# A change to a kernel

A Trainium2 kernel in raw Bass. Each change is traced through the code before it is run; then its result is given, and at the end why.

## The inputs

The reference program's inputs, by name, type and shape:

~~~text
x: float32 [100000, 64]
src: int32 [25000]
dst: int32 [25000]
edge_attr_3: float32 [25000, 3]
edge_weight: float32 [25000]
L0_gnn_w_proj: float32 [4, 64, 64]
L0_gnn_radial_score: float32 [4, 64]
L0_gnn_tangential_score: float32 [4, 64]
L0_gnn_radial_distance_scale: float32 []
L0_gnn_w_out: float32 [64, 64]
L1_gnn_nb_W: float32 [3, 64, 64]
L1_gnn_nb_b: float32 [3, 64]
L1_gnn_self_W: float32 [3, 64, 64]
L1_gnn_self_b: float32 [3, 64]
L1_gnn_att1_W: float32 [3, 128, 64]
L1_gnn_att1_b: float32 [3, 64]
L1_gnn_att2_W: float32 [3, 64, 1]
L1_gnn_att2_b: float32 [3, 1]
~~~

## The kernel

This version passes the check below. Parts that the changes do not touch are left out, as marked.

~~~python
from contextlib import ExitStack
import numpy as np
import concourse.bass as bass
from concourse import mybir
F32 = mybir.dt.float32
BF16 = mybir.dt.bfloat16
I32 = mybir.dt.int32
ALU = mybir.AluOpType
ACT = mybir.ActivationFunctionType
AX = mybir.AxisListType
ds = bass.ds
P = 128
N, F = 100000, 64
E = 25000
HEADS, LAYERS = 4, 3
H8 = 2 * HEADS
GAMMA, ZETA = -0.45, 1.05
LN_EPS = 1e-5
TE = 126
T = 200
HT = T // 2
SLOTS = T * TE
C = 4
# ... lines 24 to 33 stand in the diff
HALF = N // 2
COLS = 98
OFFSET = 1 << 23
FLIP = -2147483648 + 32767
NOWHERE = 2.0e6
FAR = 1.0e6
T1 = 196
# ... lines 41 to 48 left out
HUGE = 3.4028234663852886e38
HC = 16
KC = 13
TS16 = HC * KC
SCAN = KC * TE
RW = 8
DCH = 96
DEPTH = 6
# ... lines 57 to 63 stand in the diff
TAILP = (N - P * RW * DCH) // (2 * RW)
assert P * RW * DCH + 2 * RW * TAILP == N
def build(nc, a, out):
    ctx = ExitStack()
    with ctx:
        def sb(name, shape, dt=F32):
            return ctx.enter_context(nc.sbuf_tensor(name, shape, dt))
# ... lines 71 to 77 left out
        rowe_d = dram("row_of_edge", (1, T * P), BF16)
        dstf_d = dram("dst_float", (SORT, 1))
        run_d = dram("run_flags", (1, TS16 * TE + 1), BF16)
        same0_d = dram("same_as_before0", (1, T * 128 + 128), BF16)
# ... lines 82 to 90 left out
        big = sb("big", [P, T, ROWF])
        big1, big2, LG = big[:, :, 0:F], big[:, :, F + H8:ROWF], big[:, :, F:F + H8]
        regs = sb("regs", [P, T * F])
        den = sb("den", [P, 9 * RW * F + 192])
        flat_big = big[:, :, :].rearrange("p t f -> p (t f)")
        b1, b2 = flat_big[:, 0:T * F], flat_big[:, T * F:2 * T * F]
        dX, dC, dQ = [[den[:, k * 512:(k + 1) * 512].rearrange("p (r f) -> p r f", f=F) for k in ks]
                      for ks in (range(DEPTH), (DEPTH, DEPTH), range(DEPTH + 1, DEPTH + 3))]
        dstat = sb("dstat", [P, 2, 3, RW])
        KA, KB = b1[:, 0:512], b1[:, 512:1024]
        NI = b1[:, 1024:1536].bitcast(I32)
# ... lines 102 to 120 left out
        NXr = b2[0:RB1, 2000:2258]
        EX, EXr = b2[0:RB1, 2300:2556], b2[0:RB1, 2600:2856]
        NP, EP = b2[0:RB1, 2900:3158], b2[0:RB1, 3200:3456]
        SC, SN = b2[0:RB1, 3500:3756], b2[0:RB1, 3800:4056]
        FULL = b2[0:RB1, 4060:4061]
        N48 = b2[0:RB1, 4061:4062]
        SMB = b2[0:RB1, 4100:4228].bitcast(BF16)
        PIX = [b2[0:RB1, 4300 + k * RB1:4300 + (k + 1) * RB1] for k in range(2)]
        PADZ = b1[0:3, 9700:9700 + PADS // 6].bitcast(BF16)
        HM = b2[0:RB1, 8996:8998]
        T2 = b2[0:RB1, 9000:9256]
        EQ = [b2[0:RB1, 9300 + k * 256:9556 + k * 256] for k in range(2)]
        STEPM = b2[0:RB1, 9820:9820 + RB1]
        scat_i = [sb(f"scat_i{o}", [P, n_], I32) for o, n_ in enumerate((T, T1))]
# ... lines 135 to 138 left out
        stepn = b2[:, 1700:1956].bitcast(I32)
# ... lines 140 to 146 left out
        own0, far0 = [Gf[:, k * T:(k + 1) * T].bitcast(I32) for k in range(2)]
        wz = Gf[:, 2 * T:4 * T].rearrange("p (t r) -> p t r", r=2)
        col_e = Gf[:, 4 * T:5 * T]
        w_e = b2[:, 8300:8300 + SW]
        wr = b2[:, 10600:10600 + SW]
        DSTC = b2[:, 10000:10000 + 2 * SW]
        EHR = b2[0:HT, 4500:4628].bitcast(BF16).rearrange("r (q j) -> r q j", j=128)
        PAY = b2[:, 4700:4700 + T].bitcast(I32)
        GR = regs[:, 0:DEEP * 8 * F].rearrange("p (r c d f) -> p r c d f", c=C, d=2, f=F)
        GE = [[regs[:, 6600 + (2 * k + h) * 256:6856 + (2 * k + h) * 256].bitcast(BF16) for h in range(2)] for k in range(2)]
        EIDS = [regs[:, 7624 + k * 256:7880 + k * 256].bitcast(BF16) for k in range(2)]
        SQH = [[regs[:, 8136 + (2 * k + h) * 256:8392 + (2 * k + h) * 256].bitcast(BF16) for h in range(2)] for k in range(2)]
        LT = regs[:, 9160:9160 + 588].bitcast(BF16).rearrange("p (h k j) -> p h k j", h=2, k=3)
        PICK0 = [regs[:, 9760 + k * COLS:9760 + (k + 1) * COLS] for k in range(2 * C)]
        SRCF = late[:, 2 * T:2 * T + 4 * C]
# ... lines 162 to 174 stand in the diff
        PICKD = [regs[:, 9040 + k * COLS:9040 + (k + 1) * COLS] for k in range(C)]
        LTD = regs[:, 11200:11200 + 2 * COLS].bitcast(BF16).rearrange("p (h k j) -> p h k j", h=2, k=2)
        EPH = late[0:RB1, 0:P].bitcast(BF16)
        EPI = late[0:RB1, P:P + 256].bitcast(I32)
        SQn = den[:, 0:SCAN]
        SAME = regs[:, 1024:1024 + SCAN // 2 + 1].bitcast(BF16)[:, 0:SCAN + 1]
        NEG = regs[:, 3160:3160 + SCAN + 1]
        SL = regs[:, 6320:6320 + SCAN]
        SP_ = regs[:, 9480:9480 + SCAN]
        ccol = sb("ccol", [P, 8])
        carr = den[0:1, 2400:3168]
        FULLR = den[0:1, 2000:2000 + P]
        far = b1.rearrange("p (u f) -> p u f", f=F)[:, 0:T1, :]
        ownT = b2[:, 0:SL1 // 2]
        sameB = regs[:, 0:SL1 // 4 + 1].bitcast(BF16)
        eX = [regs[:, 6400 + k * 512:6912 + k * 512].rearrange("p (r f) -> p r f", f=F) for k in range(DEPTH)]
        SQR = [regs[0:RB1, 6400 + k * 512:6912 + k * 512] for k in range(2)]
        GEQ = [regs[0:RB1, 7424 + k * 256:7680 + k * 256].bitcast(BF16) for k in range(2)]
        PICKS = [regs[:, 7936 + k * 256:8192 + k * 256] for k in range(C)]
        RISE = regs[0:RB1, 8960:9345].bitcast(BF16)
        TAB = regs[:, 9500:9884].bitcast(BF16).rearrange("p (k j) -> p k j", k=3)
        LR = [[regs[:, 6400 + b * 768 + n_ * 256:6656 + b * 768 + n_ * 256].rearrange("p (k f) -> p k f", f=F) for n_ in range(3)] for b in range(2)]
        LR.append([t_.rearrange("p c d f -> p (c d) f") for t_ in (G[:, 0, 2:4], G[:, 1, 2:4], XC[:, 0, 2:4])])
        wb = regs[:, 9900:10668].rearrange("p (k l f) -> p k l f", k=2, l=LAYERS)
        at1 = regs[:, 10668:11436].rearrange("p (k l f) -> p k l f", k=2, l=LAYERS)
        at2 = regs[:, 11436:11874].rearrange("p (l f) -> p l f", l=LAYERS)
        QI = [regs[:, 11880 + k * T1:11880 + (k + 1) * T1].bitcast(I32) for k in range(3)]
        far_r = regs[:, 12468:12468 + T1]
        ER = regs[0:RB1, 12670:12798].bitcast(BF16).rearrange("r (q j) -> r q j", q=2)
        FT = [den[:, b * 256:(b + 1) * 256] for b in range(2)]
        F12 = [den[:, 512 + b * 512:1024 + b * 512] for b in range(2)]
        HH = [den[:, 1536 + b * 256:1792 + b * 256] for b in range(2)]
# ... lines 207 to 209 left out
        PICK = [den[:, 1024 + k * 256:1280 + k * 256] for k in range(C)]
        Z = [den[:, 2048 + b * 256:2304 + b * 256].rearrange("p (k f) -> p k f", f=F) for b in range(2)]
        REST, QROW = den[0:RB1, 2816:3072], den[0:RB1, 3072:3328]
        MR, PF, PB_, MT, DEGR = [den[0:RB1, 2560 + k * 256:2816 + k * 256] for k in range(5)]
        B1, B2, CARF, CARB = [den[0:1, 3840 + k * 100:3840 + k * 100 + RB1] for k in range(4)]
        X2 = den[0:1, 4240:4242]
        SUM = [G[:, b, 0:2].rearrange("p c d f -> p (c d) f") for b in range(2)]
        link, linkR, full, A1, A2r = [sb(n_, [1, RB1]) for n_ in ("link", "linkR", "full", "both_full", "both_fullR")]
# ... lines 218 to 224 left out
        row_of = sb("row_of", [P, 1])
        one_c = sb("one_c", [P, 1])
        perm1 = VAL1[:, :].bitcast(I32)
        rise = sb("rise", [RB1, 256])
        starts = sb("starts", [RB1, 1])
        smr = sb("smr", [RB1, 257])
# ... lines 231 to 240 stand in the diff
        rscale = sb("rscale", [P, 1])
        wT = b1[0:F, 11100:11100 + 512]
        ident = sb("ident", [P, P])
        eps_c = sb("eps_c", [P, 1])
        bank = [ctx.enter_context(nc.psum_tensor(f"bank{i}", [P, 512], F32)) for i in range(8)]
        rowstat = bank[7][:, 0:4 * RW].rearrange("p (k s r) -> p k s r", k=2, r=RW)
        s = {}
        def signal(name):
            if name not in s:
                s[name] = sem(name)
            return s[name]
# ... lines 252 to 258 left out
        def flat8(t_, b):
            return t_[:, b].rearrange("p c d f -> p (c d f)")
        def pair_major(t_):
            return t_[:, 0:T1].rearrange("p (c h q) -> p q h c", q=2, h=2)
        def by_pair(t_):
            return t_.rearrange("p (q h) f -> p q h f", h=2)
        def by_half(t_):
            return t_.rearrange("p (h q) f -> p q h f", h=2)
        def early(c):
            return isinstance(c, int) and c < 2
        def tiles(c, shift=0):
            return slice(c * C + shift, c * C + shift + C) if isinstance(c, int) else ds(c * C + shift, C)
        def one(c, k):
            return slice(c * C + k, c * C + k + 1) if isinstance(c, int) else ds(c * C + k, 1)
        def bc(ap, n):
            return ap.unsqueeze(len(ap.shape)).broadcast_to([*ap.shape, n])
# ... lines 275 to 282 left out
        RUN_A, RUN_B, RUN_C = [(name, ids) for name, ids in zip("abc", RUN_IDS)]
        def lane(tag, c):
            if tag is RUN_A:
                return ("a0", (c + 1) // 2) if c == 0 or c % 2 else ("a1", c // 2 - 1)
            return ("a0", NCH + c + (len(RUN_B[1]) if tag is RUN_C else 0))
# ... lines 288 to 305 left out
        def run_first(v, tag, c):
            n, (X_, C_, _, st), (name, i) = run_parts(tag, c), run_buf(tag, c), lane(tag, c)
# ... lines 308 to 311 left out
        def run_second(v, tag, c):
            n, (_, _, Q_, st), (name, i) = run_parts(tag, c), run_buf(tag, c), lane(tag, c)
            v.wait_ge(signal(f"{name}_sq"), i + 1)
            v.tensor_reduce(st[0:n, 1], Q_[0:n], AX.X, ALU.add).then_inc(signal(f"{name}_var"), 1)
        def run_third(v, tag, c):
            n, (X_, C_, _, st), (name, i) = run_parts(tag, c), run_buf(tag, c), lane(tag, c)
            v.wait_ge(signal(f"{name}_std"), i + 1)
            v.reciprocal(run_scale(tag, c)[0:n], st[0:n, 2])
            v.drain()
            if tag is RUN_A:
                v.scalar_tensor_tensor(C_[0:n], centred(c)[0:n], 0.0, bc(st[0:n, 2], F), ALU.max, ALU.mult).then_inc(signal("dn_free"), 1)
# ... lines 323 to 326 left out
        def run_square(s_, tag, c):
            n, (X_, C_, Q_, st), (name, i) = run_parts(tag, c), run_buf(tag, c), lane(tag, c)
# ... lines 329 to 334 left out
        def run_root(s_, tag, c):
            n, (X_, C_, _, st), (name, i) = run_parts(tag, c), run_buf(tag, c), lane(tag, c)
            s_.wait_ge(signal(f"{name}_var"), i + 1)
            s_.activation(st[0:n, 2], st[0:n, 1], ACT.Sqrt, bias=eps_c[0:n, :], scale=1.0 / F).then_inc(signal(f"{name}_std"), 1)
        def centred(d):
            return bank[(3, 6)[d % 2]][:, :].rearrange("p (r f) -> p r f", f=F)
        def dense_turn(pe, d):
# ... lines 342 to 344 left out
            for q in range(4):
                ins = pe.transpose(bank[(2, 7)[d % 2]][:, q * P:(q + 1) * P], run_rows(RUN_A, d)[:, 2 * q:2 * q + 2, :].rearrange("p r f -> p (r f)"), ident[:, :])
# ... lines 347 to 375 left out
        def run_sp(sp, tag, src, dst):
# ... lines 377 to 382 left out
            run_stored(sp, tag)
        def run_stored(eng, tag):
            n = len(tag[1])
            for c in range(n - DEPTH, n):
                eng.wait_ge(signal(f"da_out{c % DEPTH}"), run_need(tag, c))
# ... lines 388 to 406 left out
        def look_sp(sp, e):
            if e < NCH:
                if e >= 2:
                    sp.wait_ge(signal("look_hot"), e - 1)
                sp.dma_start(EIDS[e % 2], rowe_d[:, C * P * e:C * P * (e + 1)].broadcast_to([P, C * P])).then_inc(signal(f"q_in{e % 2}"), 16)
# ... lines 412 to 423 left out
        def look_pe(pe, e):
            if e < NCH:
# ... lines 426 to 429 left out
                for k in range(C):
                    o_ = bank[4 + k // 2][:, (k % 2) * 2 * COLS:(k % 2 + 1) * 2 * COLS]
                    for h in range(2):
                        for part in range(2):
                            pe.matmul(o_, GE[b][h][:, k * P:(k + 1) * P], LT[:, h, part, :], start=(h + part == 0), stop=False)
                        ins = pe.matmul(o_[:, COLS:], GE[b][h][:, k * P:(k + 1) * P], LT[:, h, 2, COLS:], start=False, stop=(h == 1))
# ... lines 436 to 450 left out
        def pairs_sp(sp):
            sp.wait_ge(signal("row_out"), 16)
            for e in range(AHEAD + 2):
# ... lines 454 to 459 left out
            for c in range(NCH):
                if c == NCH - 5:
                    sp.wait_ge(signal("g_own"), 40)
                    sp.dma_start(SAME, at(run_d, 0, [[0, H8], [SCAN, HC], [1, SCAN + 1]])).then_inc(signal("scan_ids"), 16)
                look_sp(sp, c + AHEAD + 2)
# ... lines 465 to 471 left out
            run_stored(sp, RUN_A)
# ... lines 473 to 495 left out
            return (16 * C) * (c // FARS + 1)
        def pairs(ap):
            return ap.rearrange("p c f -> p (c f)")
        def L0_sp(sp):
            sp.wait_ge(signal("sm_alpha"), 1)
            def mask(c):
# ... lines 502 to 508 stand in the diff
            for e in range(2):
                seek_dst_sp(sp, e)
            for c in range(NCH):
                if 2 <= c < NCH - 2:
                    mask(c + 2)
                for e in seeks(c):
                    seek_dst_sp(sp, e + 2)
        WHELD = 32
        WUP = bank[2][:, :].rearrange("p (c x) -> p c x", x=C * HEADS)
        BTc = den[:, 3200:3200 + TS16 * HEADS].rearrange("p (c x) -> p c x", x=C * HEADS)
        LOOKED = range(FETCHED, NC1)
        def seeks(c):
            return range(min(c, SPAN) * len(LOOKED) // SPAN, min(c + 1, SPAN) * len(LOOKED) // SPAN)
        def seek_dst_sp(sp, e):
            if e < len(LOOKED):
                if e >= 2:
                    sp.wait_ge(signal("look_hot"), NCH + e - 1)
                sp.dma_start(EIDD[e % 2], rowd_d[:, C * P * LOOKED[e]:C * P * (LOOKED[e] + 1)].broadcast_to([P, C * P])).then_inc(signal(f"q_in{e % 2}"), 16)
# ... lines 527 to 553 left out
        def L0_pool(g, top):
            run_stored(g, RUN_A)
# ... lines 556 to 573 left out
        def row_carry(v, n_, is_max):
            last, frst = [bank[2][0:1, k * P:(k + 1) * P] for k in range(2)]
# ... lines 576 to 586 left out
            v.wait_ge(signal("ends_row"), n_ + 2)
            if is_max:
# ... lines 589 to 593 left out
                v.tensor_tensor(B_[:, 0:m], B_[:, 0:m], last[:, 0:m], ALU.add)
                v.tensor_tensor(B2_[:, 0:m], B2_[:, 0:m], frst[:, 1:128], ALU.add)
                op0, op1 = ALU.add, ALU.max
            else:
# ... lines 598 to 600 left out
                v.tensor_tensor(B_[:, 0:m], B_[:, 0:m], last[:, 0:m], ALU.mult)
# ... lines 602 to 607 left out
            v.wait_ge(signal("carry_col"), n_ + 1)
            v.tensor_copy(ccol[:, 5:7], bank[2][:, 256:258])
            v.drain()
        def L0_dve(v):
            def scored(c):
                v.wait_ge(signal("g_lg"), c + 1)
                v.tensor_tensor(LG[:, tiles(c), :].rearrange("p c (r h) -> p c r h", h=HEADS),
                                bank[c % 2][:, C * F:C * F + C * H8].rearrange("p (c r h) -> p c r h", c=C, h=HEADS),
                                bc(wz[:, tiles(c), :], HEADS), ALU.add).then_inc(signal("g_row"), 1)
# ... lines 617 to 620 left out
            for e in range(AHEAD):
                look_dve(v, e)
            for c in range(NCH):
                b = c % 2
                d0, d1 = dense_of_step(c)
                look_dve(v, c + AHEAD)
# ... lines 627 to 637 left out
                if c:
                    scored(c - 1)
                norm_third(v, "g", c, b)
                if c >= 2:
                    v.wait_ge(signal("g_copy"), c - 1)
                    v.wait_ge(signal("g_tp"), c - 1)
                v.tensor_tensor(VS[:, b], XC[:, b, :, 1, :], XC[:, b, :, 0, :], ALU.subtract).then_inc(signal("g_dl"), 1)
                v.tensor_tensor(big2[:, tiles(c), :], rows[:, :, 0, :], XC[:, b, :, 0, :], ALU.add).then_inc(signal("g_own"), 1)
            v.wait_ge(signal("scan_ids"), 16)
            v.tensor_copy(ccol[:, 2:3], SAME[:, 0:1])
            v.tensor_copy(ccol[:, 3:4], SAME[:, SCAN:SCAN + 1])
# ... lines 649 to 660 stand in the diff
            v.wait_ge(signal("sm_in"), 4)
            v.wait_ge(signal("ends_row"), 1)
            segment_ends(v, SL, ALU.add, ALU.max, LOW, NEG)
            row_carry(v, 0, True)
            v.tensor_tensor_scan(SP_, NEG[:, 0:SCAN], SL, ccol[:, 5:6], ALU.add, ALU.max)
            v.drain()
# ... lines 667 to 676 left out
            v.tensor_tensor(SP_, SP_, SQn, ALU.add)
            v.drain()
            v.tensor_tensor(SP_, SP_, SL, ALU.subtract)
            v.drain()
            v.reciprocal(SP_, SP_)
            v.memset(MB[0][:, 0:1], 0.0)
# ... lines 683 to 692 stand in the diff
                    n = min(WHELD, NCH - c)
                    v.tensor_copy(WUP[:, 0:n, :], BTc[:, c:c + n, :])
                    v.drain()
                if not early(c):
                    v.wait_ge(signal("dn_tp"), len(RUN_A[1]) + 2 * (c - 1))
                v.tensor_tensor(Zs[b], big1[:, tiles(c), :].unsqueeze(2).broadcast_to([P, C, HEADS, F]),
                                bc(WUP[:, c % WHELD, :].rearrange("p (t h) -> p t h", h=HEADS), F), ALU.mult).then_inc(signal("m_z"), 1)
            def scan(c):
# ... lines 701 to 719 stand in the diff
            v.wait_ge(signal("g_copy"), NCH)
            weigh(0, 0, 0)
            for i in range(NCH + 4):
                if i + 1 < NCH:
                    weigh(i + 1, (i + 1) % 2, (i + 1) // 2)
                if 0 <= i - 2 < NCH:
# ... lines 726 to 736 left out
        def L0_act(s_):
            s_.wait_ge(signal("scores_c"), 2)
            for e in range(AHEAD + 2):
# ... lines 740 to 749 left out
            for c in range(NCH):
# ... lines 751 to 760 left out
                look_act(s_, c + AHEAD + 2)
# ... lines 762 to 765 left out
            SLk = SL.rearrange("q (k e) -> q k e", e=TE)
            for q in range(4):
                n_ = min(4, KC - 4 * q)
                s_.wait_ge(signal("sm_t"), q + 1)
                s_.activation(SLk[:, 4 * q:4 * q + n_, :], bank[q % 2][:, 0:n_ * P].rearrange("q (k e) -> q k e", e=P)[:, :, 0:TE], ACT.Copy).then_inc(signal("sm_in"), 1)
            s_.wait_ge(signal("sm_sub"), 1)
            s_.activation(SL, SL, ACT.Exp).then_inc(signal("sm_exp"), 1)
            def out_t(c):
                b = c % 2
                for q in range(2):
                    n_ = 2 * c + q
                    s_.wait_ge(signal("dn_tp"), len(RUN_A[1]) + n_ + 1)
                    s_.activation(ZTs[b][:, q * 512:(q + 1) * 512], bank[n_ % 2][:, :], ACT.Copy).then_inc(signal("dn_ev"), 1)
# ... lines 779 to 782 left out
        def L0_pe(pe):
            pe.wait_ge(signal("scores_c"), 2)
            pe.wait_ge(signal("look_table"), 2)
            for e in range(AHEAD + 1):
# ... lines 787 to 789 left out
            def turn_pairs(c):
# ... lines 791 to 794 left out
                for q in range(C // 2):
                    ins = pe.transpose(bank[b][:, q * P:(q + 1) * P], pairs(VS[:, b, 2 * q:2 * q + 2, :]), ident[:, :])
                ins.then_inc(signal("g_tp"), 1)
            def score(c):
                b = c % 2
                pe.wait_ge(signal("g_dt"), c + 1)
                for q in range(C // 2):
                    ins = pe.matmul(bank[b][:, C * F + q * 2 * H8:C * F + (q + 1) * 2 * H8], pairs(TS[:, b, 2 * q:2 * q + 2, :]), A2[:, :], start=True, stop=True)
                ins.then_inc(signal("g_lg"), 1)
            for c in range(NCH):
# ... lines 805 to 811 left out
                look_pe(pe, c + AHEAD + 1)
# ... lines 813 to 817 left out
            for k in range(3):
                ins = pe.matmul(bank[7][0:1, k * P:(k + 1) * P], ccol[:, 2 + k:3 + k], ident[:, :], start=True, stop=True)
            ins.then_inc(signal("ends_row"), 1)
            pe.wait_ge(signal("sm_lg"), 1)
            for k in range(KC):
# ... lines 823 to 825 left out
                ins = pe.transpose(bank[q % 2][:, (k % 4) * P:(k % 4 + 1) * P], LGP[:, k * P:(k + 1) * P], ident[:, :])
                if k % 4 == 3 or k == KC - 1:
                    ins.then_inc(signal("sm_t"), 1)
            for n_ in range(2):
                pe.wait_ge(signal("ends_up"), n_ + 2)
                for k in range(2):
                    ins = pe.matmul(bank[2][0:1, k * P:(k + 1) * P], ccol[:, k:k + 1], ident[:, :], start=True, stop=True)
                ins.then_inc(signal("ends_row"), 1)
                pe.wait_ge(signal("carry_row"), n_ + 1)
                for k in range(2):
                    ins = pe.matmul(bank[2][:, 256 + k:257 + k], carr[0:1, k * P:(k + 1) * P], ident[0:1, 0:1], start=True, stop=True)
                ins.then_inc(signal("carry_col"), 1)
# ... lines 838 to 847 stand in the diff
                pe.wait_ge(signal("m_z"), c + 1)
                for q in range(2):
                    n_ = 2 * c + q
                    if n_ >= 2:
                        pe.wait_ge(signal("dn_ev"), len(RUN_A[1]) + n_ - 1)
                    for k in range(C):
                        ins = pe.transpose(bank[n_ % 2][:, k * P:(k + 1) * P], Zs[b][:, k, 2 * q:2 * q + 2, :].rearrange("p h f -> p (h f)"), ident[:, :])
                    ins.then_inc(signal("dn_tp"), 1)
            def project(c):
                b = c % 2
                pe.wait_ge(signal("dn_ev"), len(RUN_A[1]) + 2 * c + 2)
# ... lines 859 to 865 stand in the diff
                pe.wait_ge(signal("n_safe"), c + 1)
# ... lines 867 to 873 stand in the diff
                    seek_dst_pe(pe, e)
            staged(NCH, [(0, turn_weighed), (1, project), (3, out_proj), (2, seek)])
        def order1_tiles_sp(sp):
            sp.wait_ge(signal("decoded1"), 1)
            sp.dma_start(at(same_d, 0, [[256, RB1], [1, 256]]), SMB).then_inc(signal("flags1"), 16)
            sp.dma_start(cross_d, smr[48:49, 256:257]).then_inc(signal("flags1"), 16)
        def rows_in(k):
            return PAIRS_IN + 16 * C * len(range(k, FETCHED, RING))
# ... lines 882 to 884 left out
        def ahead(g, use, order, issue):
            for i, c in enumerate(order):
# ... lines 887 to 898 left out
        def looked_at(l, lag):
            at_ = [LOOKUPS[l][j - lag] if j >= lag else 0 for j in range(len(LOOKUPS[l]))]
            return lambda i: [j for j, step in enumerate(at_) if step == i]
# ... lines 902 to 914 left out
        def L1_pool(g, top):
            for c in range(NC1):
# ... lines 917 to 919 left out
                for k in range(C):
                    for d, ix in enumerate((own_i, far_i)):
# ... lines 922 to 957 left out
        def L1_sp(sp):
# ... lines 959 to 964 left out
            for r in range(2):
                half = slice(r * F, (r + 1) * F)
                for k in range(2):
                    sp.dma_start(wb[half, k, :, half], a[("L1_gnn_nb_W", "L1_gnn_self_W")[k]].rearrange("l i o -> i l o")).then_inc(signal("weights1_in"), 16)
                    sp.dma_start(at1[half, k, :, half], a["L1_gnn_att1_W"][:, k * F:(k + 1) * F, :].rearrange("l i o -> i l o")).then_inc(signal("weights1_in"), 16)
                sp.dma_start(at2[half, :, 48 + 49 * r:49 + 49 * r], a["L1_gnn_att2_W"].rearrange("l f o -> f l o"), allow_slow_non_contiguous=True).then_inc(signal("weights1_in"), 16)
# ... lines 971 to 973 left out
            for c in range(NC1 + 1):
                for e in sought(c):
                    if e < NC1:
                        if e >= 2:
                            sp.wait_ge(signal("f_ge"), e - 1)
                        sp.dma_start(SQR[e % 2], q_d[:, C * P * e:C * P * (e + 1)].broadcast_to([RB1, C * P])).then_inc(signal(f"q_in{e % 2}"), 16)
# ... lines 980 to 989 left out
            for l in range(LAYERS):
                def spread(j, l=l):
# ... lines 992 to 994 left out
                    sp.dma_start(RB[b], row_d[:, C * P * c:C * P * (c + 1)].broadcast_to([P, C * P])).then_inc(signal(f"o_ids{b}"), 16)
# ... lines 996 to 998 left out
                def load(c):
# ... lines 1000 to 1003 left out
                    for n_ in range(2):
                        sp.dma_start(LR[b][1 + n_], sums_of(xt_d[n_], c)).then_inc(signal(f"q2_ld{b}"), 16)
                if l < 2:
# ... lines 1007 to 1016 left out
                    run_sp(sp, (RUN_B, RUN_C)[l], x1_d, out)
# ... lines 1018 to 1021 left out
        def L1_dve(v):
# ... lines 1023 to 1066 left out
            for l in range(LAYERS):
                rowsum_dve(v, l)
                aggregate_dve(v, l)
                if l < 2:
                    v.wait_ge(signal("s_bt"), NC1 * (l + 1))
                    v.wait_ge(signal("q_out"), NC1 * (l + 1))
                    for i in range(NC1):
                        for c in REVERSED[2 * i:2 * i + 2]:
                            lo, hi = 2 * P * c, 2 * P * (c + 1)
                            v.drain()
# ... lines 1077 to 1085 stand in the diff
                v.wait_ge(signal("f_mm"), 2 * e - 2)
            v.tensor_scalar(GEQ[e % 2], SQR[e % 2], starts[:, 0:1], None, ALU.is_ge).then_inc(signal("f_ge"), 1)
        def found(v, e):
            for h in range(2):
                v.wait_ge(signal("f_mm"), 2 * e + h + 1)
                for k in (2 * h, 2 * h + 1):
                    u = C * e + k
# ... lines 1093 to 1140 left out
        def rowsum_dve(v, l):
# ... lines 1142 to 1152 left out
            last, frst = bank[7][0:1, 0:RB1], bank[7][0:1, 128:128 + RB1]
            m = RB1 - 1
            v.tensor_tensor(B1[:, 0:m], link[:, 1:RB1], last[:, 0:m], ALU.mult)
# ... lines 1156 to 1162 left out
            v.tensor_tensor(X2, X2, last[:, 48::49], ALU.add)
# ... lines 1164 to 1195 left out
        def aggregate_dve(v, l):
# ... lines 1197 to 1214 left out
            def scan(c):
                lo, hi = 2 * P * c, 2 * P * (c + 1)
# ... lines 1217 to 1219 left out
                v.tensor_tensor_scan(ownT[:, lo:hi], sameB[:, lo:hi], bank[c % 2][:, 0:256], ownT[:, lo - 1:lo] if c else 0.0, ALU.mult, ALU.add).then_inc(signal("s_scan"), 1)
# ... lines 1221 to 1238 left out
        def L1_act(s_):
            for l in range(LAYERS):
# ... lines 1241 to 1263 left out
                dense = [(0, lambda i, l=l: run_act_step(s_, (RUN_B, RUN_C)[l - 1], i))] if l else []
# ... lines 1265 to 1285 left out
        def L1_pe(pe):
            pe.wait_ge(signal("weights1_in"), 16 * 10)
            pe.wait_ge(signal("q_made"), 1)
            for q in range(2):
                ins = pe.transpose(bank[7][0:RB1, q * P:(q + 1) * P], far_c[:, q * RB1:(q + 1) * RB1], ident[:, :])
            ins.then_inc(signal("rows_turned"), 1)
            pe.wait_ge(signal("q_made"), 2)
            def seek(i):
# ... lines 1294 to 1306 left out
                if i == FOUND + 1:
                    pe.wait_ge(signal("pos_split"), 1)
                    for q in range(2):
                        ins = pe.transpose(bank[7][0:RB1, q * P:(q + 1) * P], far_r[:, q * RB1:(q + 1) * RB1], ident[:, :])
                    ins.then_inc(signal("rows_turned"), 1)
            for l in range(LAYERS):
                order = order_of(l)
                def turn(i, l=l, order=order):
# ... lines 1315 to 1317 left out
                    if l == 0:
                        pe.wait_ge(signal("h_xc"), c + 1)
                        for q in range(4):
                            ins = pe.transpose(bank[tb(l, i)][:, q * P:(q + 1) * P], flat8(XC, b)[:, q * P:(q + 1) * P], ident[:, :])
                    else:
                        pe.wait_ge(signal(f"ring{i % RING}"), ring_need(l, i))
                        for q in range(2):
                            ins = pe.transpose(bank[tb(l, i)][:, (2 + q) * P:(3 + q) * P], far[:, C * c + 2 * q:C * c + 2 * q + 2, :].rearrange("p h f -> p (h f)"), ident[:, :])
# ... lines 1326 to 1350 left out
                pe.matmul(bank[7][0:1, 0:RB1], PF[:, 255:256], ident[0:RB1, 0:RB1], start=True, stop=True)
                pe.matmul(bank[7][0:1, 128:128 + RB1], PB_[:, 0:1], ident[0:RB1, 0:RB1], start=True, stop=True).then_inc(signal("r_x"), 1)
                pe.wait_ge(signal("r_carry"), 2 * l + 1)
                pe.matmul(bank[7][0:RB1, 256:257], CARF, ident[0:1, 0:1], start=True, stop=True)
                pe.matmul(bank[7][0:RB1, 257:258], CARB, ident[0:1, 0:1], start=True, stop=True).then_inc(signal("r_x"), 1)
                pe.wait_ge(signal("r_val"), l + 1)
                for q in range(2):
                    ins = pe.transpose(bank[7][:, 260 + q * RB1:260 + (q + 1) * RB1], MT[:, q * P:(q + 1) * P], ident[0:RB1, 0:RB1])
# ... lines 1359 to 1371 left out
                def turn_z(c, l=l):
# ... lines 1373 to 1376 left out
                    for q in range(2):
                        ins = pe.transpose(bank[b][:, q * P:(q + 1) * P], Z[b][:, 2 * q:2 * q + 2, :].rearrange("p h f -> p (h f)"), ident[:, :])
                    ins.then_inc(signal("z_t"), 1)
                def turn_back(c, l=l):
# ... lines 1381 to 1386 left out
                    if c == NC1 - 1:
                        pe.wait_ge(signal("s_last"), 2 * l + 1)
                        pe.matmul(bank[6][:, 480:481], SWAP[:, :], ownT[:, SL1 // 2 - 1:SL1 // 2], start=True, stop=True).then_inc(signal("s_swap"), 1)
                        pe.wait_ge(signal("s_last"), 2 * l + 2)
                    for q in range(2):
                        ins = pe.transpose(bank[6 + b][:, q * P:(q + 1) * P], ownT[:, 256 * c + q * P:256 * c + (q + 1) * P], ident[:, :])
# ... lines 1393 to 1398 left out
        def _(sp):
            sp.wait_ge(signal("pads_set"), 1)
            full, per = E // (2 * COLS), 2 * COLS
            halves = lambda t_: t_.rearrange("p (h j) -> p h j", j=P)[:, :, 0:COLS]
            for o, name in enumerate(("dst", "src", "edge_weight")):
                t_, landed = (NI[:, o * SW:(o + 1) * SW], "ids_in") if o < 2 else (w_e, "e_in")
                sp.dma_start(halves(t_)[0:full], a[name][0:full * per].rearrange("(p h j) -> p h j", h=2, j=COLS)).then_inc(signal(landed), 16)
                for h in range(2):
                    lo, hi = full * per + h * COLS, min(full * per + (h + 1) * COLS, E)
                    sp.dma_start(t_[full:full + 1, h * P:h * P + hi - lo], a[name][lo:hi].rearrange("(p j) -> p j", p=1)).then_inc(signal(landed), 16)
# ... lines 1409 to 1411 left out
            for r in range(2):
                half = slice(r * F, (r + 1) * F)
                sp.dma_start(wp4[half], wpj.rearrange("h f g -> f h g")).then_inc(wi, 16)
                sp.dma_start(wm[half], wpj.rearrange("(q r) f g -> r f q g", r=2)[r]).then_inc(wi, 16)
                sp.dma_start(wo[half, half], wout).then_inc(wi, 16)
                for k in range(2):
                    sp.dma_start(bias1[half, k, :], a[("L1_gnn_nb_b", "L1_gnn_self_b")[k]].rearrange("l f -> f l"), allow_slow_non_contiguous=True).then_inc(wi, 16)
                sp.dma_start(bias2[half, :], a["L1_gnn_att1_b"].rearrange("l f -> f l"), allow_slow_non_contiguous=True).then_inc(wi, 16)
                sp.dma_start(rsT[:, r * HEADS:(r + 1) * HEADS], a[("L0_gnn_radial_score", "L0_gnn_tangential_score")[r]].rearrange("h f -> f h"), allow_slow_non_contiguous=True).then_inc(wi, 16)
# ... lines 1421 to 1426 left out
            sp.dma_start(TR[:, 0:254].rearrange("r (h j) -> r h j", h=2).bitcast(F32),
                         at(key_d, 0, [[TE, HT], [HT * TE, 2], [1, 127]])).then_inc(signal("keys_back"), 16)
# ... lines 1429 to 1433 left out
            sp.dma_start(at(run_d, 1, [[TE, HT], [HT * TE, 2], [1, TE]]), SM0[:, :, 0:TE]).then_inc(signal("nodes_out"), 16)
            sp.dma_start(at(same0_d, 1, [[128, HT], [HT * 128, 2], [1, 128]]), SM0).then_inc(signal("nodes_out"), 16)
            sp.dma_start(at(run_d, 1 + T * TE, [[PADS // 3, 3], [1, PADS // 3]]), PADZ).then_inc(signal("nodes_out"), 16)
# ... lines 1437 to 1444 left out
        def _(v):
            v.memset(w_e, 0.0)
            v.memset(Gf[:, 2 * T:4 * T], 0.0)
# ... lines 1448 to 1453 left out
            v.memset(wo[:, :], 0.0)
# ... lines 1455 to 1490 left out
            cur, oth = KA, KB
            v4 = cur.rearrange("p (g q) -> p g q", q=4)[:, :, 2:4]
            v.drain()
            v.tensor_scalar(v4, v4, -1.0, None, ALU.mult)
            def exchange(cur, oth, d):
                x = cur.rearrange("p (g t d) -> p g t d", t=2, d=d)
                y = oth.rearrange("p (g t d) -> p g t d", t=2, d=d)
                v.drain()
# ... lines 1499 to 1518 stand in the diff
                if k <= 6:
                    w = 1 << k
                    m = cur.rearrange("p (g q) -> p g q", q=4 * w)[:, :, w:3 * w]
                    v.tensor_scalar(m, m, -1.0, None, ALU.mult)
                elif k == 7:
                    m = cur.rearrange("p (g q) -> p g q", q=256)
                    v.tensor_scalar(m[:, :, 0:128], m[:, :, 0:128], SG[:, 0:1], None, ALU.mult)
                    v.tensor_scalar(m[:, :, 128:256], m[:, :, 128:256], SG[:, 7:8], None, ALU.mult)
                elif k <= 13:
                    v.tensor_scalar(cur, cur, SG[:, k:k + 1], None, ALU.mult)
                elif k == 14:
                    v.tensor_scalar(cur, cur, SG[:, 6:7], None, ALU.mult)
            if cur is not KA:
                v.tensor_copy(KA, cur)
            v.drain().then_inc(signal("sorted"), 1)
            by_row_of = lambda t_: t_.rearrange("p (h j) -> p h j", j=P)[:, :, 0:COLS]
            srcs, wt, rest_s, rest_w = [by_row_of(t_) for t_ in (DSTC[:, SW:2 * SW], w_e, T1t[:, 0:SW], wr)]
            v.wait_ge(signal("e_in"), 16 * 3)
# ... lines 1537 to 1543 stand in the diff
            v.tensor_copy(LT[:, :, 0, 0:COLS], srcs)
            v.tensor_copy(LT[:, :, 0, COLS:], wt)
            v.drain()
            v.tensor_tensor(rest_s, srcs, LT[:, :, 0, 0:COLS], ALU.subtract)
            v.tensor_tensor(rest_w, wt, LT[:, :, 0, COLS:], ALU.subtract)
            v.drain()
            v.tensor_copy(LT[:, :, 1, 0:COLS], rest_s)
# ... lines 1551 to 1572 left out
            v.tensor_copy(Et[:, :, 0:TE], D2[:, 0:254].rearrange("r (q j) -> r q j", j=127)[:, :, 0:TE])
# ... lines 1574 to 1576 left out
            v.tensor_copy(EHR[:, :, 0:TE], D1[:, 0:254].rearrange("r (q j) -> r q j", j=127)[:, :, 0:TE])
# ... lines 1578 to 1585 left out
            v.tensor_copy(NTt[:, :, 0:TE], ND[:, :, 0:TE])
            v.tensor_copy(NTt[:, :, TE:TE + 1], ND[:, :, 0:1])
            v.tensor_copy(NTt[:, :, TE + 1:TE + 2], ND[:, :, TE - 1:TE])
            v.tensor_tensor(NE, ND[:, :, 0:TE], ND[:, :, 1:TE + 1], ALU.not_equal)
            v.drain()
            v.tensor_scalar(SM0[:, :, 0:TE], NE, -1.0, 1.0, ALU.mult, ALU.add)
            v.tensor_scalar(SIt[:, :, 0:TE], NE, -FAR, FAR, ALU.mult, ALU.add)
            v.drain()
            v.tensor_tensor(SIt[:, :, 0:TE], SIt[:, :, 0:TE], ND[:, :, 0:TE], ALU.add)
# ... lines 1595 to 1610 left out
            v.tensor_copy(scat_i[0][:, 0:T], bank[1][:, 0:T])
            v.tensor_scalar(own0, bank[0][:, 0:T], float(N - 1), None, ALU.min)
            v.tensor_copy(PAY, bank[2][:, 0:T])
# ... lines 1614 to 1641 left out
            v.tensor_copy(STEPM[:, 0:1], ident[0:RB1, 0:1])
            v.tensor_tensor(STEPM[:, 1:RB1], ident[0:RB1, 1:RB1], ident[0:RB1, 0:RB1 - 1], ALU.subtract)
# ... lines 1644 to 1656 left out
            v.tensor_tensor(CM, CM, ident[:, :], ALU.add)
# ... lines 1658 to 1673 left out
        def _(s_):
# ... lines 1675 to 1677 left out
            s_.activation(A2[0:F, 0:H8], bank[7][0:F, 0:H8], ACT.Copy)
            s_.activation(A2[F:P, H8:], bank[7][F:P, 0:H8], ACT.Copy).then_inc(signal("scores_c"), 1)
# ... lines 1680 to 1683 left out
        def _(pe):
            pe.wait_ge(signal("iotas"), 1)
            pe.wait_ge(signal("weights_in"), 16 * 16)
            for h in range(HEADS):
                ins = pe.transpose(bank[6][0:F, h * P:(h + 1) * P], wp4[:, h, :], ident[:, :])
            ins.then_inc(signal("scores_t"), 1)
            pe.wait_ge(signal("scores_c"), 1)
            for h in range(H8):
                ins = pe.matmul(bank[7][:, h:h + 1], wT[:, (h % HEADS) * P:(h % HEADS + 1) * P], rsT[:, h:h + 1], start=True, stop=True)
            ins.then_inc(signal("scores_t"), 1)
            for turn in range(1, 8):
                src = (KA, KB)[end_side[7 + turn - 1]]
                pe.wait_ge(signal("turn_in"), 2 * turn - 1)
                for q in range(4):
                    ins = pe.transpose(bank[0][:, q * P:(q + 1) * P], src[:, q * P:(q + 1) * P], ident[:, :])
                ins.then_inc(signal("turned"), 1)
                src = (KA, KB)[mid_side[turn - 1]]
                pe.wait_ge(signal("turn_in"), 2 * turn)
                for q in range(4):
                    ins = pe.transpose(bank[1][:, q * P:(q + 1) * P], src[:, q * P:(q + 1) * P], ident[:, :])
                ins.then_inc(signal("turned"), 1)
            pe.wait_ge(signal("natural1"), 1)
            for o_, t_, r_ in ((bank[3][0:RB1, 0:258], NX, NXr), (bank[4][0:RB1, 0:256], EX, EXr)):
                pe.matmul(o_, PIX[0], t_, start=True, stop=False)
                ins = pe.matmul(o_, PIX[1], r_, start=False, stop=True)
            ins.then_inc(signal("natural1"), 1)
            pe.wait_ge(signal("decoded"), 1)
            for n_, t_ in enumerate((NTt, SIt, Et)):
                for h in range(2):
                    ins = pe.transpose(bank[n_][:, h * HT:(h + 1) * HT], t_[:, h, :], ident[0:HT, 0:HT])
            ins.then_inc(signal("tiles_turned"), 1)
            pe.wait_ge(signal("decoded1"), 1)
            for n_, t_ in enumerate((SC, EP, NP[:, 1:257])):
                for q in range(2):
                    pe.transpose(bank[3 + n_][:, q * RB1:(q + 1) * RB1], t_[:, q * P:(q + 1) * P], ident[0:RB1, 0:RB1])
            for n_, t_ in enumerate((smr[:, 0:1], FULL, smr[:, 256:257])):
                ins = pe.matmul(bank[5][0:1, 200 + n_ * RB1:200 + (n_ + 1) * RB1], t_, ident[0:RB1, 0:RB1], start=True, stop=True)
# ... lines 1721 to 1727 left out
        def _(g):
# ... lines 1729 to 1733 left out
            g.memset(ident[:, :], 0.0)
            g.memset(SWAP[:, :], 0.0)
# ... lines 1736 to 1739 left out
            g.affine_select(ident[:, :], ident[:, :], [[-1, P]], ALU.not_equal, 1.0, base=0, channel_multiplier=1)
            g.affine_select(SWAP[:, 0:F], SWAP[:, 0:F], [[-1, F]], ALU.not_equal, 1.0, base=-F, channel_multiplier=1)
            g.affine_select(SWAP[:, F:P], SWAP[:, F:P], [[-1, F]], ALU.not_equal, 1.0, base=0, channel_multiplier=1)
# ... lines 1743 to 1763 left out
            staged(NCH, [(0, fetch_own), (LEAD, fetch_far)])
# ... lines 1765 to 1775 left out
            for c in range(FETCHED):
# ... lines 1777 to 1799 left out
~~~

## The check

Each version is built for the chip and then run in the instruction-level simulator with its race detector on. The run must end, and the outputs must be finite and agree with the reference within bounds. A version can fail by a data race, a semaphore race, a deadlock, NaN or inf, wrong values, a read of memory that it has not written, or a refusal by the build. The simulator fills memory that was never written with NaN and refuses most reads of bytes that still belong to an earlier tile.

## Change 1, to the kernel above

~~~diff
--- before.py
+++ after.py
@@ -24,10 +24,10 @@
 NCH = T // C
 RING = 5
 DEEP = 12
-LEAD = 8
+LEAD = 3
 FARS = 3
 ROWF = 2 * F + H8
-AHEAD = 4
+AHEAD = 2
 PAIRS_IN = 16 * T // RING
 SORT = 32768
 SW = SORT // P
@@ -57,7 +57,7 @@
 SPAN = NCH - 2
 PADS = (TS16 - T) * TE
 RUN_IDS = [[*range(DCH + 2)], [*range(49)], [*range(49, DCH + 2)]]
-FETCHED = 20
+FETCHED = 16
 BROUGHT = [c for c in range(1, T1 // C) if c % 5 in (0, 3)]
 def dense_of_step(c):
     return (2 * c - 1 if c else 0, 2 * c if 0 < c < NCH - 1 else None)
@@ -162,13 +162,13 @@
         hotb = sb("hotb", [P, 4])
         Zs = [t_[:, :, :, :, :].rearrange("p b c d f -> p (b c d f)").rearrange("p (c h f) -> p c h f", c=C, f=F) for t_ in (G, XC)]
         ZTs = [SQ[:, :, :, :, :].rearrange("p b c d f -> p (b c d f)"), den[:, 1024:2048]]
-        LGP = regs[:, 9480:9480 + TS16 * H8]
+        LGP = regs[:, 8000:8000 + TS16 * H8]
         BT = den[:, 3200:3200 + TS16 * HEADS].rearrange("p (t h) -> p t h", h=HEADS)
-        MB = [regs[0:F, k * 256:(k + 1) * 256].bitcast(BF16) for k in range(4)]
+        MB = [regs[:, k * 256:(k + 1) * 256].bitcast(BF16) for k in range(4)]
         XT = [regs[:, o:o + 512] for o in (10544, 11528)]
         CM = regs[:, 11400:11528]
-        GH = [den[0:F, 2048 + k * 512:2560 + k * 512] for k in range(2)]
-        CARRY = [den[0:F, 4100 + k:4101 + k] for k in range(2)]
+        GH = [den[:, 2048 + k * 512:2560 + k * 512] for k in range(2)]
+        CARRY = [den[:, 4100 + k:4101 + k] for k in range(2)]
         EIDD = [regs[:, 2048 + k * 256:2304 + k * 256].bitcast(BF16) for k in range(2)]
         GED = [[regs[:, 4800 + (2 * k + h) * 256:5056 + (2 * k + h) * 256].bitcast(BF16) for h in range(2)] for k in range(2)]
         SQD = [[regs[:, 8000 + (2 * k + h) * 256:8256 + (2 * k + h) * 256].bitcast(BF16) for h in range(2)] for k in range(2)]
@@ -231,10 +231,12 @@
         SWAP = sb("SWAP", [P, P])
         tiny_c = sb("tiny_c", [P, 1])
         wp4 = b2[:, 8600:8600 + HEADS * F].rearrange("p (h f) -> p h f", f=F)
-        wm = sb("wm", [P, 2, F])
+        wm = b2[:, 11000:11128].rearrange("p (q f) -> p q f", f=F)
+        wm2 = sb("wm2", [P, 2, 2, F])
+        wo2 = sb("wo2", [P, F])
         rsT = sb("rsT", [F, H8])
         A2 = sb("A2", [P, 2 * H8])
-        wo = sb("wo", [P, P])
+        wo = b2[:, 11200:11328]
         bias1 = sb("bias1", [P, 2, LAYERS])
         bias2 = sb("bias2", [P, LAYERS])
         bias3 = sb("bias3", [P, LAYERS])
@@ -502,7 +504,7 @@
                 if c >= 4:
                     sp.wait_ge(signal("n_scan"), c - 3)
                 lo = 0 if c else 1
-                sp.dma_start(MB[c % 4][:, lo:], same0_d[:, 512 * c + lo:512 * c + 512].broadcast_to([F, 512 - lo])).then_inc(signal(f"n_mask{c % 4}"), 16)
+                sp.dma_start(MB[c % 4][:, lo:], same0_d[:, 512 * c + lo:512 * c + 512].broadcast_to([P, 512 - lo])).then_inc(signal(f"n_mask{c % 4}"), 16)
             for c in range(4):
                 mask(c)
             sp.wait_ge(signal("tables_out"), 48)
@@ -649,12 +651,12 @@
             v.tensor_reduce(ccol[:, 4:5], SAME[:, 1:SCAN], AX.X, ALU.min)
             v.tensor_scalar(NEG, SAME, -1.0, -LOW, ALU.add, ALU.mult)
             v.drain().then_inc(signal("ends_up"), 1)
-            scored(NCH - 1)
-            v.memset(LGP, 0.0)
-            v.drain()
             last = HC - 1
             LPv = LGP.rearrange("p (k h c) -> p k h c", k=KC, h=H8)
+            v.memset(LPv[:, T - last * KC:, :, last], 0.0)
             v.tensor_copy(LPv[:, :, :, 0:last], LG[:, 0:last * KC].rearrange("p (c k) h -> p k h c", c=last))
+            scored(NCH - 1)
+            v.drain()
             v.tensor_copy(LPv[:, 0:T - last * KC, :, last], LG[:, last * KC:T])
             v.drain().then_inc(signal("sm_lg"), 1)
             run_stored(v, RUN_A)
@@ -683,10 +685,13 @@
             v.drain()
             v.tensor_tensor(SL, SL, SP_, ALU.mult).then_inc(signal("sm_alpha"), 1)
             BTv = BT.rearrange("p (c k) h -> p k h c", c=HC)
-            for q, n_ in enumerate((8, KC - 8)):
+            for q in range(4):
+                n_ = min(4, KC - 4 * q)
                 v.wait_ge(signal("sm_back"), q + 1)
-                B = bank[4 + q][0:TE, 0:n_ * F].rearrange("p (k h c) -> p k h c", h=HEADS, c=HC)
-                v.tensor_copy(BTv[0:TE, 8 * q:8 * q + n_], B)
+                B = bank[4 + q % 2][0:TE, 0:n_ * P].rearrange("p (k r h c) -> p k r h c", r=2, h=HEADS, c=HC)
+                v.tensor_copy(BTv[0:TE, 4 * q:4 * q + n_], B[:, :, 0])
+                v.drain()
+                v.tensor_tensor(BTv[0:TE, 4 * q:4 * q + n_], BTv[0:TE, 4 * q:4 * q + n_], B[:, :, 1], ALU.add).then_inc(signal("alpha_out"), 1)
             v.drain()
             def weigh(c, b, j):
                 if c % WHELD == 0:
@@ -701,19 +706,15 @@
                 b = c % 2
                 v.wait_ge(signal(f"n_mask{c % 4}"), 16 * (c // 4 + 1))
                 v.wait_ge(signal("m_mm"), c + 1)
-                v.tensor_tensor_scan(bank[4 + b][0:F, :], MB[c % 4], bank[4 + b][0:F, :], CARRY[1 - b] if c else 0.0, ALU.mult, ALU.add).then_inc(signal("n_scan"), 1)
+                v.tensor_tensor_scan(bank[4 + b][:, :], MB[c % 4], bank[4 + b][:, :], CARRY[1 - b] if c else 0.0, ALU.mult, ALU.add).then_inc(signal("n_scan"), 1)
                 v.drain()
             def guard(c):
                 b = c % 2
                 if c >= 2:
                     v.wait_ge(signal("n_proj"), c - 1)
-                RS = bank[4 + b][0:F, :]
+                RS = bank[4 + b][:, :]
                 v.tensor_copy(CARRY[b], RS[:, 511:512])
-                v.tensor_scalar(GH[b], RS, 0.0, HUGE, ALU.max, ALU.min)
-                v.drain()
-                v.tensor_scalar(RS, RS, 0.0, -HUGE, ALU.min, ALU.max)
-                v.drain()
-                v.tensor_tensor(GH[b], GH[b], RS, ALU.add).then_inc(signal("n_safe"), 1)
+                v.tensor_scalar(GH[b], RS, 0.0, HUGE, ALU.max, ALU.min).then_inc(signal("n_safe"), 1)
             def renew(c):
                 v.wait_ge(signal("n_proj"), c + 1)
                 v.tensor_tensor(big2[:, tiles(c), :], bank[6 + c % 2][:, 0:C * F].rearrange("p (c f) -> p c f", f=F), big2[:, tiles(c), :], ALU.add).then_inc(signal("n_rows"), 1)
@@ -838,10 +839,11 @@
             pe.wait_ge(signal("sm_alpha"), 1)
             SLk = SL.rearrange("q (k e) -> q k e", e=TE)
             for k in range(KC):
-                o_ = bank[4 + k // 8][0:TE, (k % 8) * F:(k % 8 + 1) * F]
-                pe.matmul(o_, SLk[:, k, :], ident[:, 0:F], start=True, stop=False)
-                ins = pe.matmul(o_, SLk[:, k, :], SWAP[:, 0:F], start=False, stop=True)
-                if k in (7, KC - 1):
+                q = k // 4
+                if q >= 2 and k % 4 == 0:
+                    pe.wait_ge(signal("alpha_out"), q - 1)
+                ins = pe.transpose(bank[4 + q % 2][0:TE, (k % 4) * P:(k % 4 + 1) * P], SLk[:, k, :], ident[:, :])
+                if k % 4 == 3 or k == KC - 1:
                     ins.then_inc(signal("sm_back"), 1)
             def turn_weighed(c):
                 b = c % 2
@@ -859,7 +861,7 @@
                 if c >= 2:
                     pe.wait_ge(signal("n_safe"), c - 1)
                 for q in range(2):
-                    ins = pe.matmul(bank[4 + b][0:F, :], wm[:, q, :], ZTs[b][:, q * 512:(q + 1) * 512], start=(q == 0), stop=(q == 1))
+                    ins = pe.matmul(bank[4 + b][:, :], wm2[:, q, :, :].rearrange("p s f -> p (s f)"), ZTs[b][:, q * 512:(q + 1) * 512], start=(q == 0), stop=(q == 1))
                 ins.then_inc(signal("m_mm"), 1)
             def out_proj(c):
                 b = c % 2
@@ -867,7 +869,7 @@
                 if c >= 2:
                     pe.wait_ge(signal("n_rows"), c - 1)
                 for k in range(C):
-                    ins = pe.matmul(bank[6 + b][:, k * F:(k + 1) * F], GH[b][:, k * P:(k + 1) * P], wo[0:F, 0:F], start=True, stop=True)
+                    ins = pe.matmul(bank[6 + b][:, k * F:(k + 1) * F], GH[b][:, k * P:(k + 1) * P], wo2[:, :], start=True, stop=True)
                 ins.then_inc(signal("n_proj"), 1)
             def seek(c):
                 for e in seeks(c):
@@ -1077,9 +1079,6 @@
                             v.tensor_tensor_scan(ownT[:, lo:hi][:, ::-1], sameB[:, lo + 1:hi + 1][:, ::-1], ownT[:, lo:hi][:, ::-1],
                                                  ownT[:, hi:hi + 1] if c < NC1 - 1 else 0.0, ALU.mult, ALU.max).then_inc(signal("h_own"), 1)
                         run_step(v, (RUN_B, RUN_C)[l], i)
-                if l == 1:
-                    run_stored(v, RUN_B)
-                    run_stored(v, RUN_C)
         def above(v, e):
             v.wait_ge(signal(f"q_in{e % 2}"), 16 * (NCH // 2 + len(LOOKED[e % 2::2]) + e // 2 + 1))
             if e >= 2:
@@ -1499,20 +1498,29 @@
                 v.tensor_tensor(y[:, :, 0, :], x[:, :, 0, :], x[:, :, 1, :], ALU.min)
                 v.tensor_tensor(y[:, :, 1, :], x[:, :, 0, :], x[:, :, 1, :], ALU.max)
                 return oth, cur
+            def exchange_turned(turned, cur, oth, d):
+                t_ = turned.rearrange("p (g t d) -> p g t d", t=2, d=d)
+                x = cur.rearrange("p (g t d) -> p g t d", t=2, d=d)
+                y = oth.rearrange("p (g t d) -> p g t d", t=2, d=d)
+                v.tensor_copy(x[:, :, 1, :], t_[:, :, 1, :])
+                v.drain()
+                v.tensor_tensor(y[:, :, 0, :], t_[:, :, 0, :], x[:, :, 1, :], ALU.min)
+                v.tensor_tensor(y[:, :, 1, :], t_[:, :, 0, :], x[:, :, 1, :], ALU.max)
+                return oth, cur
             turns = 0
             for k in range(1, 16):
                 if k >= 9:
                     v.drain().then_inc(signal("turn_in"), 1)
                     turns += 1
                     v.wait_ge(signal("turned"), 2 * turns - 1)
-                    v.tensor_copy(cur, bank[0][:, :])
-                    for st in range(k - 9, -1, -1):
+                    cur, oth = exchange_turned(bank[0][:, :], cur, oth, 1 << (k - 9))
+                    for st in range(k - 10, -1, -1):
                         cur, oth = exchange(cur, oth, 1 << st)
                     mid_side.append(0 if cur is KA else 1)
                     v.drain().then_inc(signal("turn_in"), 1)
                     v.wait_ge(signal("turned"), 2 * turns)
-                    v.tensor_copy(cur, bank[1][:, :])
-                for st in range(min(k, 8) - 1, -1, -1):
+                    cur, oth = exchange_turned(bank[1][:, :], cur, oth, 1 << 7)
+                for st in range((min(k, 8) if k < 9 else 7) - 1, -1, -1):
                     cur, oth = exchange(cur, oth, 1 << st)
                 end_side.append(0 if cur is KA else 1)
                 v.drain()
@@ -1537,7 +1545,10 @@
             v.wait_ge(signal("weights_in"), 16 * 16)
             v.tensor_scalar(DSTC, NF, float(N - 1), None, ALU.min)
             v.tensor_scalar(w_e, w_e, rscale[:, 0:1], -1.0, ALU.mult, ALU.mult)
-            v.tensor_scalar(wm[:, :, :], wm[:, :, :], 1.0 / HEADS, None, ALU.mult)
+            for k, sign in enumerate((1.0, -1.0)):
+                half = slice(k * F, (k + 1) * F)
+                v.tensor_scalar(wm2[:, :, k, :], wm[:, :, :], sign / HEADS, None, ALU.mult)
+                v.tensor_scalar(wo2[half, :], wo[half, half], sign, None, ALU.mult)
             v.tensor_scalar(hotb[:, 0:1], PI, -2.0, None, ALU.mult)
             v.drain().then_inc(signal("floats_made"), 1)
             v.tensor_scalar(hotb[:, 1:2], hotb[:, 0:1], -1.0, None, ALU.add)
~~~

### Trace

1. Hunks in order.
- Constants: `LEAD` 8→3, `AHEAD` 4→2, `FETCHED` 20→16 (lookahead, `LOOKED`, `q_in`, `ring` counts).
- `LGP` moves to regs 8000. `MB`, `GH`, `CARRY` grow to 128 partitions.
- `wm`, `wo` move into `b2`; `wm2`, `wo2` are added.
- The mask DMA broadcasts to P.
- The `LGP` fill is reordered around `scored(NCH - 1)`.
- `BT` is filled in four quarters, with new semaphore `alpha_out`.
- `scan` and `guard` work on 128 partitions, and two drains go.
- PE: transposes into banks 4/5, `project` with `wm2`, `out_proj` with `wo2`.
- `run_stored(v, RUN_B/RUN_C)` is removed at l == 1.
- Sort: `exchange_turned` reads banks 0/1 directly.
- Setup: `wm2` and `wo2` are computed.

2. Constants. NCH = 50 and NC1 = 49, so `LOOKED` is range(16, 49), 33 entries. `seeks(c)` is min(c,48)*33//48 up to the same for c+1: c=0 gives none, c=47 gives 32, so all 33 occur once. `q_in` counts use `len(LOOKED[e % 2::2])`, now 17 and 16, and adapt. `rows_in` uses `len(range(k, FETCHED, RING))`, giving 4,3,3,3,3. `fetch_far` at lag 3 still follows a lookup led by 2, and ring `DEEP` = 12 exceeds both. Can SP block? At c = 45 it waits `g_own` 40 before `look_sp(49)`; lookups through 48 were issued at c = 44, and tile group 39 needs none later. No cycle in the printed lines.

3. `LGP` place. TS16*H8 = 208*8 = 1664, so it spans 8000..9664. It meets the end of `EIDS` (to 8136), `SQH` 8136..9160, `LT` 9160..9748, and the start of `SP_` (9480). Is a lookup still reading `LT` when DVE writes `LGP`? DVE has passed `look_dve(v, c + AHEAD)` for all c, up to index 51, past the last lookup 49. The body is left out, but the product of PE lies in banks 4/5 and its consumer is in that family, so PE is done with `LT`. `SP_` is written after `sm_in` 4, which follows all `sm_t`, so PE has finished reading `LGP`. `SQD` (8000..9024) is fed by IDs that SP loads only after `sm_alpha`. Separate in time.

4. `LGP` contents. last = 15, last*KC = 195, T-195 = 5. The memset covers k = 5..12 at c = 15; the first copy covers c = 0..14 from LG tiles 0..194; the final copy covers k = 0..4 from tiles 195..199. Tiles 196..199 come from `scored(49)`, and `v.drain()` stands before the final copy. The first copy needs tiles through 194, scored by `scored(48)` and followed by the `ends_up` drain. Every element is written once.

5. `BT` return. KC = 13 gives groups of 4,4,4,1. PE increments `sm_back` at k = 3,7,11,12, total 4; DVE waits 1..4. For q=2 PE waits `alpha_out` 1, and for q=3 it waits 2, each the release of the same bank. Each transpose is [128,126] into [126,128]; four fill 512 fp32, one bank. Row order of SL is (r,h,c), so `B[:, :, 0] + B[:, :, 1]` equals the old ident plus SWAP sum. The add has one PSUM input, three free dimensions, and a drain before its reread of `BTv`. `project(0)` writes bank 4 after `m_z`, which DVE signals after the last bank reads and a drain. Closed.

6. Signed halves. `wm2[:, q, k, :]` is ±wm/HEADS; flattened it gives 128 columns, so bank rows 0..63 hold S and 64..127 hold -S. The scan is linear with the same mask. `GH` holds relu(S) and relu(-S), capped at HUGE; `wo2` is +wo over -wo. Their product is clip(S)·wo, as before. Infinite values clip the same way. K = 128 operands have matching start partitions.

7. Are the new rows of `MB` initialised? The mask DMA covers P rows from column `lo`, and `v.memset(MB[0][:, 0:1], 0.0)` widens with the view, giving column 0. Regs 0..1024 held `GR` on all partitions already. `GH` is den 2048..3072 and `CARRY` 4100..4101; `BT` is 3200..4032. No overlap, and the dense buffers are released by `run_stored(v, RUN_A)`.

8. Removed drains in `guard`. `CARRY[b]` is written, then `GH` with `n_safe`, with no drain afterwards. `scan(c+1)` reads `CARRY` as a pointer scalar. Does anything order it? `m_mm` c+2 comes from `project(c+1)`, which waited only `n_safe` c, that is guard(c-1). Thus the PE chain does not cover it. The trailing drain of `scan` precedes guard. Between lie the `GH` instruction and, mid-loop, the large `tensor_tensor` of `weigh`. The Trainium skill's VectorE page warns that a [P,1] operand read directly after its writer is stale, and that one intervening DVE op removes it; here at least the `GH` op intervenes. Whether a drain stands among the loop's other lines is not visible. Hardware values are safe; a stricter detector leaves a residual risk.

9. `n_safe` sits on the later of two DVE reads of the bank, and the VectorE queue is strict FIFO. PE's rewrite at `project(c+2)` waits `n_safe` c+1. Closed.

10. `wm`, `wo` in `b2` 11000..11128 and 11200..11328. Printed neighbours are `wr` 10600..10856 and `DSTC` 10000..10512: disjoint. DMAs fill them, `weights_in` 256 is waited, then DVE derives `wm2`/`wo2`. Halves at partition 64 match on source and destination. Later PE lines use only the new names. Net SBUF growth is 64 columns, 256 bytes, small.

11. Sort. For k = 9 the first part is one turned exchange at distance 1, then range(-1,-1,-1) is empty; for k = 15 distance 64 then 5..0. The second part is 128 then 6..0. The exchange count is unchanged, so `mid_side` and `end_side` parity hold. `x[:, :, 1, :]` is copied, drained, then used with one PSUM operand. PE finished reading `cur` before `turned`. The next `turn_in` rides a drain, so bank rewrites wait for these reads.

12. Removed `run_stored(v, ...)`. `eX` spans regs 6400..9472 and `LR` reuses it in layer 2. SP's `run_sp` ends in `run_stored(sp, tag)` before its later loads, so those loads are ordered behind the stores. Direct DVE overwrites in layer 2 are not visible; the printed destinations (`ownT`, `B1`, `X2`) are not `eX`.

13. Weighing. No certain fault follows. The riskiest new access is the `CARRY` read in `scan`, closed for the chip by the intervening `GH` instruction; if the detector demands a drain, it would be reported as a race. The layer 2 release is the second risk. The forecast is a pass.

Verdict before the run: it passes the check (chance of passing: 70 in 100).

### Result

The version failed with a data race.

~~~text
RaceCondition: Single-core race (core 0)
READ(den) without proper synchronization with prior op WRITE(den) which is DVE instruction #1705, but this READ is only synchronized with DVE instructions through #1704.
Prior Instruction I-4956 : DVE TensorCopy out=[dt.float32@den_set+4100:[[4800, 128], [1, 1]]] in=[dt.float32@bank4_set+511:[[512, 128], [1, 1]]] 
Current Instruction I-4962 : DVE TensorScalarPtr wait:S[m_mm]>=2 out=[dt.float32@bank5_set:[[512, 128], [1, 512]]] in=[dt.bfloat16@regs_set+512:[[25600, 128], [1, 512]], dt.float32@den_set+4100:[[4800, 128], [1, 1]], dt.float32@bank5_set:[[512, 128], [1, 512]]] op0=AluOpType.mult reverse0=False op1=AluOpType.add reverse1=False apply_transpose=False is_tensor_scalar_addr=False is_scalar_tensor_tensor=True is_tensor_tensor_scan=True negate_second_output=False  update:S[n_scan]++1
~~~

## Trying a fix

Step 8 found it: I-4956 is `guard(0)` writing `CARRY[0]` at den 4100, DVE #1705; I-4962 is `scan(1)` reading it, synchronized only through #1704. The dropped drains covered this. A drain directly after the copy restores that order and also completes its bank read before `n_safe`.

~~~diff
--- before.py
+++ after.py
@@ -715,4 +715,5 @@
                 RS = bank[4 + b][:, :]
                 v.tensor_copy(CARRY[b], RS[:, 511:512])
+                v.drain()
                 v.tensor_scalar(GH[b], RS, 0.0, HUGE, ALU.max, ALU.min).then_inc(signal("n_safe"), 1)
             def renew(c):
~~~

Every `scan(c + 1)` now follows a drain that completes the copy into `CARRY`. `GH` needs none: PE takes it through `n_safe`, and the trailing drain of the next `scan` precedes its rewrite. No count or address changes, and DVE waits for nothing from another engine, so no deadlock is added. What remains is a second fault hidden by the first, likeliest at the removed layer 2 waits on `RUN_B` and `RUN_C`. Chance of passing: 86 in 100.

The patched version passed the check.

The run confirms the named pair: with one `v.drain()` between the `CARRY` copy and the `GH` instruction the check passes. The patched version was not run on a chip. The patch cures the fault with a real order of write before read. It gives back one of the two deleted drains, in another place. A drain after `GH` would also order the copy before the next `scan`, but it would leave the order of the copy's bank read before `n_safe` to the queue. No run tested the `run_stored` removal alone. Most of the loop that calls `scan` and `guard` is among the left-out lines 726 to 736, so that every `scan(c + 1)` follows the drain of `guard(c)` is not shown by the printed code; the message shows it for `guard(0)` and `scan(1)`, and the passing run agrees for the rest.

## Why change 1 failed

The deciding rule comes from the message: a later DVE instruction does not count as synchronized with an earlier DVE write by queue order alone. Before the change, two drains in `guard` stood between the copy and the next scan.

The Trainium skill's VectorE page agrees that same-engine order is not enough. By its trn2 measurement of one intervening DVE op, a chip likely reads the right value here, and only the checker objects; not run.

The trace in hindsight. Step 8 reached the exact pair and then let it go. It closed on "at least the `GH` op intervenes" and named a stricter detector only as a residual risk, although the check runs with its race detector on and the detector decides the result. "Hardware values are safe" states a measurement of other instruction pairs as a guarantee.

The printed `guard`, `scan` and `weigh` offer no replacement for the deleted drains except the drain in `weigh` when `c % WHELD == 0`, which cannot cover every trip. The same VectorE page says that AWS's compiler treats a same-engine read-after-write as needing a semaphore.

Step 13 ranked the pair as riskiest but called it closed for the chip and forecast a pass. Its second risk, the removed `run_stored` of step 12, is also in the patched version, since the repair does not touch it, and that version passed; that settles nothing about a chip.

To carry over. When a change deletes drains along with the arithmetic between them, list every earlier write those drains also covered, such as a carry cell read by the next scan, and require a drain or a semaphore between that write and its read. An intervening compute instruction on the same engine, without a drain or a semaphore, did not satisfy the race detector here.
